# A change to a kernel

A Trainium2 kernel in raw Bass. Each change is traced through the code before it is run; then its result is given, and at the end why.

## The inputs

From the reference program:

~~~python
kernel_name = 'mk_gnn_preln_d2_gnn_r8_2c064e'
~~~

The reference program's inputs, by name, type and shape:

~~~text
x: float32 [1250, 512]
src: int32 [20000]
dst: int32 [20000]
L0_gnn_ln1_g: float32 [512]
L0_gnn_ln1_b: float32 [512]
L0_gnn_Wl: float32 [512, 512]
L0_gnn_Wr: float32 [512, 512]
L0_gnn_att: float32 [8, 64]
L0_gnn_gat_bias: float32 [512]
L0_gnn_ln2_g: float32 [512]
L0_gnn_ln2_b: float32 [512]
L0_gnn_W1: float32 [512, 2048]
L0_gnn_b1: float32 [2048]
L0_gnn_W2: float32 [2048, 512]
L0_gnn_b2: float32 [512]
L1_gnn_ln_g: float32 [3, 512]
L1_gnn_ln_b: float32 [3, 512]
L1_gnn_W: float32 [3, 512, 512]
L1_gnn_b: float32 [3, 512]
~~~

## The kernel

This version passes the check below. Parts that the changes do not touch are left out, as marked.

~~~python
from contextlib import ExitStack
import concourse.bass as bass
from concourse import mybir
ALU = mybir.AluOpType
ACT = mybir.ActivationFunctionType
AX = mybir.AxisListType
F32 = mybir.dt.float32
BF16 = mybir.dt.bfloat16
FP16 = mybir.dt.float16
I32 = mybir.dt.int32
F32R = mybir.dt.float32r
P = 128
# ... lines 13 to 15 left out
LN_EPS = 1e-5
SLOPE = 0.2
class Count:
    def __init__(self, sem):
        self.sem, self.value = sem, 0
    def up(self, by=1):
        self.value += by
        return self.sem, by
    def now(self):
        return self.sem, self.value
def over(ap, axis, n):
    shape = list(ap.shape)
    shape.insert(axis, n)
    return ap.unsqueeze(axis).broadcast_to(shape)
# ... lines 30 to 33 left out
def build(nc, ins, out):
    N, D = ins["x"].shape
    E = ins["src"].shape[0]
    HEADS, C = ins["L0_gnn_att"].shape
    F = ins["L0_gnn_W1"].shape[1]
    LAYERS = ins["L1_gnn_W"].shape[0]
    NB = -(-N // P)
    NP = NB * P
    LAST = N - (NB - 1) * P
    KC = D // P
    FC = F // P
    EP = 125
    EJ = E // EP
    LOW = 32
    HIGH = NP // LOW
# ... lines 49 to 51 left out
    NG = (E + NB * (PAIR - 1)) // PAIR
    NC = 2 * NG
# ... lines 54 to 61 left out
    TW = D + HEADS
    ZRING = 2
    QUAD = 2 * PAIR
    LINEAR_TILES = 512 // (2 * HEADS)
    COUNT_AT = 5 * 512
    W1_PARTS = 2 * KC
    BATCH, QUARTET = 16, 4
    BATCHES = EJ // BATCH
    VECTORS = KC * (4 + 2 * LAYERS) + FC
    TWO = 2
    NG2 = NB // TWO
    DIGITS_BY_VECTOR = LOW // 2
    assert NB == 10 and E == EP * EJ and EJ % BATCH == 0 and N <= 2048 and N < PACK and SG * SK == NC and NP % LOW == 0
    with ExitStack() as ctx:
        sem = lambda n: ctx.enter_context(nc.semaphore(n))
        count = lambda n: Count(sem(n))
# ... lines 78 to 80 left out
        bank = ctx.enter_context(nc.psum_tensor("bank", [P, 8, 512], F32))
# ... lines 82 to 89 left out
        columns = sb("columns", [P, VECTORS])
        b2 = sb("b2", [P, D])
        eps = sb("eps", [P, 1])
        zero = sb("zero", [P, 1])
        state = sb("state", [P, NB, D])
# ... lines 95 to 98 left out
        SLOTS = NB + 2
        stat = sb("stat", [P, SLOTS, 6])
        moments = sb("moments", [P, SLOTS, 2])
        deviation = sb("deviation", [P, SLOTS, 1])
# ... lines 103 to 121 left out
            def take(self, *shape, dt=F32):
                size = 1
                for n in shape:
                    size *= n
                words = size if dt in (F32, I32) else -(-size // 2)
                at = self.room(words)
                ap = self.base[:, at:at + words]
                if dt is not F32:
                    ap = ap.bitcast(dt)
                if len(shape) > 1:
                    names = " ".join(f"a{i}" for i in range(len(shape)))
                    ap = ap.rearrange(f"p ({names}) -> p {names}", **{f"a{i}": n for i, n in enumerate(shape)})
                return ap
# ... lines 135 to 144 left out
        plan = Plan(W1_AT - EARLY, W1_AT)
        iota_node = plan.take(NP, dt=FP16)
        gat_bias = plan.take(D)
# ... lines 148 to 154 left out
        att_relu = plan.take(D)
        ident_half = plan.take(P, dt=BF16)
        local_half = plan.take(NC, dt=BF16)
        x_in = Plan(0).take(NB, D)
        plan = Plan(0, W1_AT - EARLY)
        xr_hi, xr_lo = plan.rounded("xr_hi", NB, D), plan.rounded("xr_lo", NB, D)
        linear = plan.rounded("linear", NB, 2, HEADS)
        after_right = plan.at
# ... lines 163 to 169 stand in the diff
        ranked = Plan(W1_AT).take(HIGH * EJ)
        in_counts = lambda: Plan(0, NB * NP, counts[:, :, :].rearrange("p b n -> p (b n)"))
        sort = in_counts()
        digit = sort.take(EJ, dt=BF16)
        digits = sort.take(HIGH, EJ, dt=BF16)
        match = sort.take(HIGH * EJ, dt=BF16)
        running = sort.take(HIGH * EJ, dt=BF16)
        src_in, dst_in, digit_i = sort.take(EJ, dt=I32), sort.take(EJ, dt=I32), sort.take(EJ, dt=I32)
        place, quotient = sort.take(EJ), sort.take(EJ)
        place_hi, place_lo, src_half, dst_half = [sort.take(EJ, dt=FP16) for _ in range(4)]
        iota_four = sort.take(max(NC, EJ), QUARTET, dt=FP16)
        total, shifted, per_digit, base_of = [sort.take(HIGH) for _ in range(4)]
# ... lines 182 to 187 left out
        products = [ranked[:, side * KC * D:(side + 1) * KC * D] for side in range(2)]
# ... lines 189 to 191 left out
        plan = Plan(after_right, W1_AT - EARLY)
# ... lines 193 to 198 left out
        plan = in_counts()
# ... lines 200 to 213 left out
        plan = Plan(0, after_right)
# ... lines 215 to 222 left out
        plan = Plan(agg_at, W1_AT - EARLY)
# ... lines 224 to 228 left out
        plan = Plan(FC * D, W1_AT)
# ... lines 230 to 247 left out
        plan = Plan(W1_AT)
# ... lines 249 to 252 left out
        plan = Plan(0, W1_AT)
        hw_hi = [plan.rounded(f"hw_hi{i}", NB, D) for i in range(2)]
        hw_lo = [plan.rounded(f"hw_lo{i}", NB, D) for i in range(2)]
        plan = Plan(second_at, W1_AT)
# ... lines 257 to 262 left out
        R0 = slice(0, EP)
        H8 = slice(0, HEADS)
        edge_view = lambda ap: ap.rearrange("(p j) -> p j", j=EJ)
        w_view = lambda ap: ap.rearrange("(k p) n -> p k n", p=P)
# ... lines 267 to 269 left out
        for name, n in (("L0_gnn_ln1_g", KC), ("L0_gnn_ln1_b", KC), ("L0_gnn_ln2_g", KC), ("L0_gnn_ln2_b", KC),
                        ("L1_gnn_ln_g", KC * LAYERS), ("L1_gnn_ln_b", KC * LAYERS), ("L0_gnn_b1", FC)):
            vectors[name] = at
            vector_rows.append((name, at, n))
            at += n
        assert at == VECTORS
# ... lines 276 to 290 stand in the diff
        ROWS_AT = {5: 3, 7: 4, 9: 5, 11: 6, FC + 4: 7, FC + 6: 8, FC + 8: 9}
        TURN_AT = {n + 2: b for n, b in ROWS_AT.items()}
        SMALL_AT = {n + 3: b for n, b in ROWS_AT.items()}
# ... lines 294 to 300 left out
        w2_part = lambda f: max(i for i, f0 in enumerate(W2_PARTS) if f0 <= f)
        def place_of(b, halves):
            g = group_of(b)
            q = b - GROUPS[g][0]
            return halves[g % 2][:, :, q * P:(q + 1) * P]
# ... lines 306 to 312 stand in the diff
        d_again = [sem(f"again{i}_in") for i in range(DEPTH)]
# ... lines 314 to 320 stand in the diff
        x_averaged, x_rooted, x_scaled = ([count(f"{name}_{nth}") for nth in ("first", "second")] for name in ("x_averaged", "x_rooted", "x_scaled"))
        once_normed = count("once_normed")
        averaged, rooted = count("averaged"), count("rooted")
        att_split, att_weighted, att_folded = count("att_split"), count("att_weighted"), count("att_folded")
# ... lines 325 to 330 stand in the diff
        sources_kept, linear_added, targets_kept = count("sources_kept"), count("linear_added"), count("targets_kept")
        scores_laid, scores_turned, ends_laid, ends_summed = count("scores_laid"), count("scores_turned"), count("ends_laid"), count("ends_summed")
        carries_laid, carries_spread, shifted_down, exp_ready = count("carries_laid"), count("carries_spread"), count("shifted_down"), count("exp_ready")
        exp_turned, agg_zero, weights_ready = count("exp_turned"), count("agg_zero"), count("weights_ready")
# ... lines 335 to 343 left out
        most_ready, most_turned, flag_ready, counts_rounded = count("most_ready"), count("most_turned"), count("flag_ready"), count("counts_rounded")
        first_h, rows3_ready, rows3_turned, rows3_moved, trans_hi_ready, trans_lo_ready = count("first_h"), count("rows3_ready"), count("rows3_turned"), count("rows3_moved"), count("trans_hi_ready"), count("trans_lo_ready")
        w_hi_ready, w_lo_ready, conv_projected, hw_hi_ready, hw_ready = count("w_hi_ready"), count("w_lo_ready"), count("conv_projected"), count("hw_hi_ready"), count("hw_ready")
        aggregated, agg_taken, rows_final = count("aggregated"), count("agg_taken"), count("rows_final")
# ... lines 348 to 356 stand in the diff
                    src = src.rearrange("l d -> (l d)")
# ... lines 358 to 363 stand in the diff
            for b in range(NB):
                s.wait_ge(tile_ready.sem, 2 * b + 1)
                s.dma_start(left_table[b * P:(b + 1) * P, :], tile[2 * (b % 2)]).then_inc(d_tile[b % 2], 16)
            w1_rows = w_view(ins["L0_gnn_W1"])
            for i in range(W1_PARTS):
                k, half = i // 2, slice(i % 2 * F // 2, (i % 2 + 1) * F // 2)
                s.wait_ge(tile_summed.sem, 2 * (NG // W1_PARTS * i + 1))
                s.dma_start(w1[:, k, half], w1_rows[:, k, half]).then_inc(d_w1, 16)
            w2_rows = w_view(ins["L0_gnn_W2"])
            s.wait_ge(tile_summed.sem, NC)
# ... lines 374 to 377 left out
            for b in range(NB):
# ... lines 379 to 381 left out
                s.dma_start(x_again[0:n, :], ins["x"][b * P:b * P + n, :]).then_inc(d_x2, 16)
            s.wait_ge(hidden_done.sem, 2 * FC)
            s.dma_start(w_first, w_view(ins["L1_gnn_W"][0, :, :])).then_inc(d_layer_w, 16)
            s.wait_ge(hidden_done.sem, len(steps))
            for i in range(LAYERS):
                s.dma_start(layer_bias[:, i, :], spread(ins["L1_gnn_b"][i, :])).then_inc(d_layer_b, 16)
            for i in range(1, LAYERS):
                s.wait_ge(w_lo_ready.sem, SPLITS * i)
                s.dma_start(w_raw, w_view(ins["L1_gnn_W"][i, :, :])).then_inc(d_layer_w, 16)
            for b in range(NB):
                n = rows_in(b)
# ... lines 393 to 399 stand in the diff
            s.wait_ge(d_bias, 32)
            s.wait_ge(d_w1, 16 * W1_PARTS)
            s.wait_ge(d_layer_b, 16 * LAYERS)
# ... lines 403 to 408 stand in the diff
                   allow_small_or_imprecise_dtypes=True).then_inc(*digits_low.up())
            g.memset(ident[:, :], 0.0).then_inc(*go.up())
            g.memset(ones[:, :], 1.0).then_inc(*go.up())
            g.wait_ge(*go.now())
            g.affine_select(out=ident[:, :], in_=ident[:, :], compare_op=ALU.not_equal, fill=1.0,
                            base=0, pattern=[[-1, P]], channel_multiplier=1)
# ... lines 415 to 446 stand in the diff
                    g.indirect_dma_start(out=gathered[n % DEPTH][:, i, :], out_offset=None, in_=left_table,
                                         in_offset=bass.IndirectOffsetOnAxis(ap=src_of[:, c:c + 1], axis=0)).then_inc(landed[n % DEPTH], 16)
# ... lines 449 to 473 left out
        def tensor(t):
            def turn(rows_ap, psum, done):
                for k in range(KC):
                    ins_ = t.transpose(bank[:, psum, k * P:(k + 1) * P], rows_ap[:, k * P:(k + 1) * P], ident[:, :])
                ins_.then_inc(*done.up())
            def projections():
                def turn_block(b):
                    t.wait_ge(twice_normed.sem, b + 1)
                    if b < 2:
                        t.wait_ge(columns_ready.sem, 1)
# ... lines 484 to 487 left out
                yield
                for b in range(NB):
                    if b + 1 < NB:
                        turn_block(b + 1)
# ... lines 492 to 510 stand in the diff
                        t.wait_ge(batch_hot.sem, n + 1)
                    for psum, rows in ((6, pick_dst[n % 3]), (7, pick_src[n % 2])):
                        ins_ = t.matmul(bank[0:out_rows, psum, 0:width], rows[R0, at[0], 0:out_rows, at[1]], pick_col[n % 2][R0, at[0], 0:width, at[1]],
# ... lines 514 to 520 stand in the diff
                t.matmul(bank[R0, 6, 0:radix], earlier[R0, R0], per_digit[R0, 0:radix], start=False, stop=True).then_inc(*digit_starts.up())
            t.wait_ge(constants.sem, 1)
# ... lines 523 to 538 stand in the diff
                ins_ = t.transpose(flat[:, k * P:(k + 1) * P], key_rows[:, k, :], ident[:, :])
            ins_.then_inc(*keys_turned.up())
            def spread_local(m):
# ... lines 542 to 545 left out
                for q in range(QUAD // P):
                    c = QUAD // P * m + q
                    ins_ = t.matmul(bank[:, 4 + m % 2, q * P:(q + 1) * P], local_half[:, c:c + 1].broadcast_to([P, P]), ident_half, start=True, stop=True)
                ins_.then_inc(*local_spread.up())
            def add_right(n):
# ... lines 551 to 553 left out
                for i in range(2):
                    mine = hot_t[n // 2 % 2][:, (n % 2 * 2 + i) * P:(n % 2 * 2 + i + 1) * P]
                    for part in (xr_hi, xr_lo):
                        ins_ = t.matmul(bank[:, 2 * (n % ZRING) + i, :], mine, part[:, bass.ds(at, 1), :].rearrange("p b n -> p (b n)"),
                                        start=False, stop=(part is xr_lo), skip_group_check=True)
                ins_.then_inc(*rows_added.up())
                for i in range(2):
# ... lines 561 to 565 left out
                    ins_ = t.matmul(bank[:, 6 + c // LINEAR_TILES % 2, at_column:at_column + 2 * HEADS], mine,
# ... lines 567 to 572 left out
            for k in range(2 * ZRING):
                ins_ = t.matmul(bank[:, k, :], iota_node[:, 0:P], iota_node[:, 0:512], start=True, stop=True)
# ... lines 575 to 581 left out
            for k in range(SK):
                ins_ = t.transpose(flat[:, k * P:(k + 1) * P], score_rows[:, k, :], ident[:, :])
# ... lines 584 to 589 left out
            for k in range(SK):
                ins_ = t.transpose(flat[:, k * P:(k + 1) * P], turned[:, k * P:(k + 1) * P], ident[:, :])
            ins_.then_inc(*exp_turned.up())
            for n in range(NG):
# ... lines 594 to 608 left out
                for i in range(2):
# ... lines 610 to 612 left out
                    for at in range(0, NP, 512):
                        end = min(NP, at + 512)
                        ins_ = t.matmul(flat[:, COUNT_AT + at:COUNT_AT + end], low_hot[n // 2 % 2][:, :, c % QUARTET], code_hot[c % 4][:, at:end],
# ... lines 616 to 628 left out
            def hidden_product(n):
# ... lines 630 to 636 left out
                for i, (a, b, k) in enumerate(terms):
                    ins_ = t.matmul(bank[:, s, 0:cols], a[:, k, :], b[:, k, 0:cols], start=(i == 0), stop=(i == len(terms) - 1))
                ins_.then_inc(*hidden_done.up())
            def output_product(n):
# ... lines 641 to 643 left out
                for q, b in enumerate(GROUPS[g]):
# ... lines 645 to 649 left out
                    for i, (a, w) in enumerate(three((hidden_hi[s], hidden_lo[s]), (w2_hi[s], w2_lo[s]))):
                        ins_ = t.matmul(bank[0:rows, 2 + q, :], a[:, q * P:q * P + rows], w, start=(f == 0 and i == 0), stop=(f == FC - 1 and i == 2))
# ... lines 652 to 672 left out
            def project_of(i, b):
# ... lines 674 to 679 left out
                for n, (a, w, k) in enumerate(terms):
                    ins_ = t.matmul(bank[:, 6 + s, :], a[:, k, :], w[:, k, :], start=(n == 0), stop=(n == len(terms) - 1))
# ... lines 682 to 685 left out
            def convolutions(exact):
                def aggregate(i, b, first, end):
# ... lines 688 to 693 left out
                    for s in range(first, end):
                        t.wait_ge(hw_ready.sem, i * NB + s + 1)
                        for part in (hw_hi, hw_lo):
# ... lines 697 to 699 left out
                            ins_ = t.matmul(bank[0:n, r % SUMS3, :], lhs, rhs, start=(s == 0 and part is hw_hi), stop=(s == NB - 1 and part is hw_lo))
# ... lines 701 to 751 left out
        def scalar(a):
            def roots(n):
                for _ in range(n):
                    k = rooted.value
                    a.wait_ge(averaged.sem, k + 1)
                    a.activation(deviation[:, k % SLOTS, :], moments[:, k % SLOTS, 1:2], ACT.Sqrt, bias=eps[:, :]).then_inc(*rooted.up())
            def move_turned(dest, psum, gain, offset):
                for k in range(KC):
                    ins_ = a.activation(dest[:, k, :], bank[:, psum, k * P:(k + 1) * P], ACT.Identity,
                                        bias=column(offset[0], offset[1] + k), scale=column(gain[0], gain[1] + k))
                return ins_
            def one_hot(out_ap, gap_ap, iota_ap, minus_ap):
                a.activation(gap_ap, iota_ap, ACT.Abs, bias=minus_ap).then_inc(*ao.up())
                a.wait_ge(*ao.now())
                return a.activation(out_ap, gap_ap, ACT.Relu, bias=ones[0:iota_ap.shape[0], 0:1], scale=-1.0)
            def projections():
# ... lines 768 to 774 stand in the diff
                for b in range(NB):
                    if b + 1 < NB:
                        evict_block(b + 1)
                        yield
                    for side in range(2):
                        n = 2 * b + side
                        for k in range(KC - 1):
                            yield
                        a.wait_ge(projected.sem, n + 1)
                        if b >= 2 and side == 0:
# ... lines 785 to 797 stand in the diff
                a.activation(x_scale[:, nth, blocks], x_moments[:, nth, blocks, 1], ACT.Sqrt, bias=eps[:, :]).then_inc(*x_rooted[nth].up())
            def x_norm(nth, g):
                a.wait_ge(x_scaled[nth].sem, g + 1)
                for b in range(g * TWO, (g + 1) * TWO):
                    scale, shift = x_scale[:, nth, b:b + 1], x_shift[:, nth, b:b + 1]
                    if nth == 0:
# ... lines 804 to 812 stand in the diff
                    x_root(0, t)
                if 0 <= t - 1 < NG2:
                    x_norm(0, t - 1)
                if 0 <= t - 2 < NG2:
# ... lines 817 to 824 stand in the diff
                a.activation(gap_t, bank[:, 4 + m % 2, :], ACT.Abs, bias=minus_own[:, :]).then_inc(*ao.up())
                if m >= 2:
                    a.wait_ge(rows_added.sem, 2 * (m - 1))
                    a.wait_ge(linear_added.sem, 2 * (m - 1))
                a.wait_ge(*ao.now())
# ... lines 830 to 1026 left out
        def vector(v):
# ... lines 1028 to 1033 left out
            def normalise(k, out_ap, rows_ap):
                v.wait_ge(rooted.sem, k + 1)
                v.reciprocal(rstd[:, k % SLOTS, :], deviation[:, k % SLOTS, :]).then_inc(*vo.up())
                v.wait_ge(*vo.now())
                return v.tensor_scalar(out_ap, rows_ap, moments[:, k % SLOTS, 0:1], rstd[:, k % SLOTS, :], ALU.subtract, ALU.mult)
            def divide(result, raw, value, by):
                v.tensor_scalar(raw, value, 1.0 / by, -(by - 1) / 2.0 / by, ALU.mult, ALU.add).then_inc(*vo.up())
                v.wait_ge(*vo.now())
                return v.tensor_scalar(result, raw, ROUND, ROUND, ALU.add, ALU.subtract)
            def by_digit(ap, radix):
                return ap[R0, 0:radix * EJ].rearrange("p (k j) -> p k j", j=EJ)
            def count_digits(radix):
# ... lines 1046 to 1053 stand in the diff
                v.tensor_copy(total[R0, 0:radix], s3[:, :, EJ - 1]).then_inc(*vo.up())
                v.tensor_copy(shifted[R0, 1:radix], s3[:, 0:radix - 1, EJ - 1]).then_inc(*vo.up())
                v.wait_ge(*vo.now())
                v.tensor_tensor(per_digit[R0, 0:radix], total[R0, 0:radix], shifted[R0, 0:radix], ALU.subtract).then_inc(*digit_counts.up())
            def start_digits(radix):
                v.wait_ge(*digit_counts.now())
                v.wait_ge(digit_starts.sem, digit_counts.value)
                return v.scalar_tensor_tensor(base_of[R0, 0:radix], bank[R0, 6, 0:radix], -1.0, shifted[R0, 0:radix], ALU.add, ALU.subtract)
# ... lines 1062 to 1072 stand in the diff
                    v.tensor_reduce(is_run[:, :], ident[:, :].rearrange("p (g h) -> p g h", h=HEADS), AX.X, ALU.add)
                    v.tensor_copy(ident_half, ident[:, :]).then_inc(*vo.up())
                    v.tensor_copy(to_rows[:, :].rearrange("q (g h) -> q g h", h=HEADS), over(ident[0:HEADS, 0:HEADS], 1, SG))
                v.wait_ge(*vo.now())
                divide(place_hi[R0, :], quotient[R0, :], place[R0, :], by).then_inc(*vo.up())
                v.wait_ge(*vo.now())
                v.scalar_tensor_tensor(place_lo[R0, :], place_hi[R0, :], -float(by), place[R0, :], ALU.mult, ALU.add).then_inc(*vo.up())
            def hot_batches(nth, out_rows, width, row, col):
# ... lines 1081 to 1083 left out
                v.wait_ge(constants.sem, 1)
                first, end = nth * BATCHES, (nth + 1) * BATCHES
                for n in range(first, end + 1):
                    if n < end:
                        if n >= 3:
                            v.wait_ge(picked.sem, n - 2)
                        v.tensor_tensor(pick_dst[n % 3][R0, :, 0:out_rows, :], numbers(out_rows), by_four(row, n, out_rows), ALU.is_equal).then_inc(*hot_once.up())
                    if n > first:
                        hot = pick_dst[(n - 1) % 3][R0, :, 0:out_rows, :]
                        v.wait_ge(hot_src.sem, n)
                        v.tensor_tensor(hot, hot, by_four(dst_half, n - 1, out_rows), ALU.mult).then_inc(*batch_hot.up())
                    if n < end:
                        if n >= 2:
                            v.wait_ge(picked.sem, n - 1)
                        v.tensor_tensor(pick_col[n % 2][R0, :, 0:width, :], numbers(width), by_four(col, n, width), ALU.is_equal).then_inc(*hot_columns.up())
                        v.wait_ge(hot_once.sem, n + 1)
                        v.tensor_tensor(pick_src[n % 2][R0, :, 0:out_rows, :], pick_dst[n % 3][R0, :, 0:out_rows, :], by_four(src_half, n, out_rows), ALU.mult).then_inc(*hot_src.up())
            def x_average(nth, g):
# ... lines 1102 to 1109 stand in the diff
                    ins_ = v.bn_aggr(x_moments[:, nth, b, :], stat[:, b, :])
                ins_.then_inc(*x_averaged[nth].up())
            def x_rows_scale(nth, g):
                blocks = slice(g * TWO, (g + 1) * TWO)
                v.wait_ge(x_rooted[nth].sem, g + 1)
# ... lines 1115 to 1126 stand in the diff
                        x_rows_scale(0, t - 1)
                    if 0 <= t - 2 < NG2:
# ... lines 1129 to 1138 stand in the diff
                v.memset(block_before[:, 0:1], 0.0).then_inc(*vo.up())
                v.wait_ge(*vo.now())
                v.tensor_copy(block_before[:, 1:NB], block_end[:, 0:NB - 1]).then_inc(*vo.up())
# ... lines 1142 to 1144 left out
                v.tensor_scalar(block_n, block_n, 1.0, float(PAIR - 1), ALU.max, ALU.add).then_inc(*vo.up())
# ... lines 1146 to 1148 left out
                v.tensor_tensor_scan(pair_end, pairs, pairs, 0.0, ALU.add, ALU.max).then_inc(*vo.up())
# ... lines 1150 to 1155 left out
                v.tensor_tensor(b3, b3, over(shift[R0, :], 2, HPB), ALU.add).then_inc(*vo.up())
                p3 = passed.rearrange("p (g b) -> p g b", b=NB - 1)
                v.tensor_tensor(p3, over(pair_at[:, 1:NB], 1, NG), over(iota[:, 0:NG], 2, NB - 1), ALU.is_le).then_inc(*vo.up())
                v.wait_ge(*vo.now())
                v.tensor_reduce(block_f, p3, AX.X, ALU.add).then_inc(*vo.up())
                v.wait_ge(*vo.now())
                v.tensor_copy(block_of[:, :], block_f[0:1, :]).then_inc(*vo.up())
            for k in range(DIGITS_BY_VECTOR):
                v.memset(digits[:, k, :], float(k)).then_inc(*vo.up())
            v.wait_ge(d_edges, 32)
            v.tensor_scalar(digit_i[R0, :], dst_in[R0, :], LOW - 1, None, ALU.bitwise_and).then_inc(*vo.up())
            v.tensor_copy(src_half[R0, :], src_in[R0, :]).then_inc(*vo.up())
# ... lines 1168 to 1175 stand in the diff
            v.wait_ge(picked.sem, BATCHES)
            v.tensor_copy(digit_i[R0, :], bank[R0, 6, 0:EJ]).then_inc(*vo.up())
            v.tensor_scalar(dst_half[R0, :], bank[R0, 6, 0:EJ], 1.0, None, ALU.add).then_inc(*vo.up())
            v.wait_ge(*vo.now())
            v.tensor_scalar(digit_i[R0, :], digit_i[R0, :], LOW.bit_length() - 1, None, ALU.arith_shift_right).then_inc(*vo.up())
            v.tensor_copy(src_half[R0, :], bank[R0, 7, 0:EJ]).then_inc(*vo.up())
            v.wait_ge(*vo.now())
            v.tensor_copy(digit[R0, :], digit_i[R0, :]).then_inc(*vo.up())
            count_digits(HIGH)
            start_digits(HIGH).then_inc(*base_ready.up())
# ... lines 1186 to 1477 left out
            first = []
# ... lines 1479 to 1562 left out
~~~

## The check

Each version is built for the chip and then run in the instruction-level simulator with its race detector on. The run must end, and the outputs must be finite and agree with the reference within bounds. A version can fail by a data race, a semaphore race, a deadlock, NaN or inf, wrong values, a read of memory that it has not written, or a refusal by the build. The simulator fills memory that was never written with NaN and refuses most reads of bytes that still belong to an earlier tile. The race detector takes semaphore waits and drains, with what follows from them, as order. Queue order serves between TensorE's matmuls and transposes, except in the row-tile case below; on another engine it does not order a compute instruction's write after an earlier compute instruction's read, whatever the distance. It also counts as data races, when nothing orders them, two engines on one PSUM bank and 32-partition quadrant, reads included; two matmuls from different row tiles of one tiling mode into one bank and quadrant; and two Pool instructions in which different Q7 cores both read or both write the same 16 partitions, the cores being counted from each operand's start partition. A wait on an engine's compute instruction covers its earlier compute instructions. Most reads of SBUF or PSUM bytes last written under another tensor's name are refused, padding included.

## Change 1, to the kernel above

~~~diff
--- before.py
+++ after.py
@@ -163,7 +163,7 @@
         w_left = plan.take(KC, D)
         w_right = plan.take(KC, D)
         trans = [plan.take(KC, P) for _ in range(3)]
-        wa = plan.take(2, KC, HEADS)
+        wa = plan.take(KC, 2, HEADS)
         att_linear = plan.take(D)
         tile = [plan.take(TW) for _ in range(4)]
         scratch = plan.take(NG * (NB - 1) + NG + 4 * NC)
@@ -276,15 +276,13 @@
         column = lambda name, k: columns[:, vectors[name] + k:vectors[name] + k + 1]
         rows_in = lambda b: min(P, N - b * P)
         STEPS = NB + NB * 2 * KC
-        NORM_STEPS = [2, 4, 6, 6, 6]
-        LOW_STEPS, COLUMN_STEPS, HIGH_STEPS = 20, 10, 12
-        PLACE_STEPS = STEPS - sum(NORM_STEPS) - LOW_STEPS - COLUMN_STEPS - HIGH_STEPS
-        SPLIT_FIRST = (sum(NORM_STEPS) + LOW_STEPS - 1) // (2 * KC + 1)
+        NORM_STEPS = [6, 18, 3, 3, 0]
+        COUNT_STEPS, LOW_STEPS, HIGH_STEPS = 24, 24, 18
+        PLACE_STEPS = STEPS - COUNT_STEPS - LOW_STEPS - HIGH_STEPS
+        SPLIT_FIRST = (COUNT_STEPS + LOW_STEPS - 1) // (2 * KC + 1)
         def advance(program, steps):
             for _ in range(steps):
                 next(program, None)
-        def beside(program, steps, j):
-            advance(program, (j + 1) * steps // EJ - j * steps // EJ)
         steps = [(g, f) for g in range(len(GROUPS)) for f in range(FC)]
         LAST_STEP = len(steps) - 1
         group_of = lambda b: next(g for g, blocks in enumerate(GROUPS) if b in blocks)
@@ -306,7 +304,8 @@
         def three(one, other):
             (one_hi, one_lo), (other_hi, other_lo) = one, other
             return (one_hi, other_hi), (one_lo, other_hi), (one_hi, other_lo)
-        d_edges, d_x, d_vectors, d_wide = sem("edges_in"), sem("x_in"), sem("vectors_in"), sem("att_in")
+        d_edges, d_vectors, d_wide = sem("edges_in"), sem("vectors_in"), sem("att_in")
+        d_x = [sem(f"x{t}_in") for t in range(NG2)]
         d_w, d_bias, d_w1 = sem("w_in"), sem("bias_in"), sem("w1_in")
         d_tile = [sem(f"tile{i}_out") for i in range(2)]
         d_gather = [sem(f"left{i}_in") for i in range(DEPTH)]
@@ -314,7 +313,7 @@
         d_w2 = [sem(f"w2_{i}_in") for i in range(len(W2_PARTS) - 1)]
         d_x2, d_layer_w, d_layer_b, d_out = sem("x_again_in"), sem("layer_w_in"), sem("layer_b_in"), sem("rows_out")
         vo, ao, to, go = count("vector_order"), count("scalar_order"), count("tensor_order"), count("gpsimd_order")
-        padded, constants, digits_low, digits_high = count("pad_zero"), count("constants"), count("digits_low"), count("digits_high")
+        padded, constants, digits_low, digits_high, eps_ready, matched = count("pad_zero"), count("constants"), count("digits_low"), count("digits_high"), count("eps_ready"), count("matched")
         vectors_turned, columns_ready = count("vectors_turned"), count("columns_ready")
         digit_counts, digit_starts, base_ready, block_sums = count("digit_counts"), count("digit_starts"), count("base_ready"), count("block_sums")
         hot_once, hot_columns, hot_src, batch_hot, picked = count("hot_once"), count("hot_columns"), count("hot_src"), count("batch_hot"), count("picked")
@@ -325,6 +324,7 @@
         right_hi, right_split = count("right_hi"), count("right_split")
         twice_normed, biased = count("twice_normed"), count("biased")
         x_turned, trans_ready, projected, tile_ready = count("x_turned"), count("trans_ready"), count("projected"), count("tile_ready")
+        rows_kept, att_projected = count("rows_kept"), count("att_projected")
         slots_ready, keys_laid, keys_turned, keys_copied = count("slots_ready"), count("keys_laid"), count("keys_turned"), count("keys_copied")
         halves_ready, z_primed, local_spread, hot_t_ready = count("halves_ready"), count("z_primed"), count("local_spread"), count("hot_t_ready")
         seeded, rows_added, rows_weighted, pair_scored = count("seeded"), count("rows_added"), count("rows_weighted"), count("pair_scored")
@@ -348,9 +348,13 @@
         def sync(s):
             s.dma_start(src_in[R0, :], edge_view(ins["src"])).then_inc(d_edges, 16)
             s.dma_start(dst_in[R0, :], edge_view(ins["dst"])).then_inc(d_edges, 16)
-            s.dma_start(x_in[:, 0:NB - 1, :], ins["x"][0:(NB - 1) * P, :].rearrange("(b p) d -> p b d", p=P)).then_inc(d_x, 16)
-            s.wait_ge(padded.sem, 1)
-            s.dma_start(x_in[0:LAST, NB - 1, :], ins["x"][(NB - 1) * P:N, :]).then_inc(d_x, 16)
+            def load_x(t):
+                for b in range(t * TWO, (t + 1) * TWO):
+                    if b == NB - 1:
+                        s.wait_ge(padded.sem, 1)
+                    s.dma_start(x_in[0:rows_in(b), b, :], ins["x"][b * P:b * P + rows_in(b), :]).then_inc(d_x[t], 16)
+            for t in range(NG2 - 1):
+                load_x(t)
             for name, at, n in vector_rows:
                 src = ins[name]
                 if len(src.shape) == 2:
@@ -358,6 +362,7 @@
                 s.dma_start(columns_in[at:at + n, :], src.rearrange("(k p) -> k p", p=P)).then_inc(d_vectors, 16)
             s.dma_start(att_linear, spread(ins["L0_gnn_att"].rearrange("h c -> (h c)"))).then_inc(d_wide, 16)
             s.dma_start(w_left, w_view(ins["L0_gnn_Wl"])).then_inc(d_w, 16)
+            load_x(NG2 - 1)
             s.dma_start(w_right, w_view(ins["L0_gnn_Wr"])).then_inc(d_w, 16)
             s.dma_start(gat_bias, spread(ins["L0_gnn_gat_bias"])).then_inc(d_bias, 16)
             s.dma_start(b2[:, :], spread(ins["L0_gnn_b2"])).then_inc(d_bias, 16)
@@ -393,7 +398,8 @@
                 s.wait_ge(rows_final.sem, b + 1)
                 s.dma_start(out[b * P:b * P + n, :], state[0:n, b, :]).then_inc(d_out, 16)
             s.wait_ge(d_edges, 32)
-            s.wait_ge(d_x, 32)
+            for t in range(NG2):
+                s.wait_ge(d_x[t], 32)
             s.wait_ge(d_vectors, 16 * len(vector_rows))
             s.wait_ge(d_wide, 16)
             s.wait_ge(d_w, 32)
@@ -403,6 +409,8 @@
             s.wait_ge(d_layer_w, 16 * LAYERS)
             s.wait_ge(d_out, 16 * NB)
         def gpsimd(g):
+            g.memset(eps[:, :], LN_EPS).then_inc(*eps_ready.up())
+            g.wait_ge(*eps_ready.now())
             g.memset(x_in[PAD_FROM:P, NB - 1, :], 0.0).then_inc(*padded.up())
             g.wait_ge(*padded.now())
             g.iota(digits[:, DIGITS_BY_VECTOR:LOW, :], [[1, LOW - DIGITS_BY_VECTOR], [0, EJ]], base=DIGITS_BY_VECTOR, channel_multiplier=0,
@@ -415,32 +423,26 @@
             g.affine_select(out=earlier, in_=ones[:, :], compare_op=ALU.is_ge, fill=0.0,
                             base=-1, pattern=[[1, P]], channel_multiplier=-1)
             g.iota(iota[:, :], [[1, max(NC, EJ)]], base=0, channel_multiplier=0, allow_small_or_imprecise_dtypes=True)
-            g.memset(eps[:, :], LN_EPS)
             g.memset(zero[:, :], 0.0)
             g.iota(minus_own[:, :], [[0, 1]], base=0, channel_multiplier=-1, allow_small_or_imprecise_dtypes=True)
             g.iota(iota_four, [[1, max(NC, EJ)], [0, QUARTET]], base=0, channel_multiplier=0, allow_small_or_imprecise_dtypes=True)
             g.iota(iota_node, [[1, NP]], base=0, channel_multiplier=0, allow_small_or_imprecise_dtypes=True).then_inc(*constants.up())
             g.iota(digits[:, LOW:HIGH, :], [[1, HIGH - LOW], [0, EJ]], base=LOW, channel_multiplier=0,
                    allow_small_or_imprecise_dtypes=True).then_inc(*digits_high.up())
-            g.wait_ge(d_w, 32)
-            g.wait_ge(att_split.sem, 1)
-            for p, w in zip(products, (w_left, w_right)):
-                g.tensor_tensor(p.rearrange("p (k n) -> p k n", n=D), w, over(att_linear, 1, KC), ALU.mult).then_inc(*att_weighted.up())
             g.wait_ge(d_bias, 32)
             def split_right(b):
                 g.wait_ge(right_hi.sem, b + 1)
                 g.tensor_tensor(xr_lo[:, b, :], tile[2 * (b % 2) + 1][:, 0:D], as_float(xr_hi[:, b, :]), ALU.subtract)
                 g.tensor_tensor(linear[:, b, 1, :], tile[2 * (b % 2) + 1][:, D:TW], as_float(linear[:, b, 0, :]), ALU.subtract).then_inc(*right_split.up())
-            steps_done = 0
-            for b in range(NB):
-                g.wait_ge(twice_normed.sem, b + 1)
-                g.tensor_tensor(state[:, b, :], state[:, b, :], gat_bias, ALU.add).then_inc(*biased.up())
-                if b % TWO == TWO - 1:
-                    steps_done += NORM_STEPS[b // TWO]
-                while right_split.value < (steps_done - 1) // (2 * KC + 1):
+            def add_bias(first, end):
+                for b in range(first, end):
+                    g.wait_ge(twice_normed.sem, b + 1)
+                    g.tensor_tensor(state[:, b, :], state[:, b, :], gat_bias, ALU.add).then_inc(*biased.up())
+            for nth, (bias_end, split_end) in enumerate(((2 * TWO, SPLIT_FIRST), (NB, NB))):
+                g.wait_ge(matched.sem, nth + 1)
+                add_bias(biased.value, bias_end)
+                while right_split.value < split_end:
                     split_right(right_split.value)
-            while right_split.value < NB:
-                split_right(right_split.value)
             def gather(landed, n):
                 for i in range(2):
                     c = 2 * n + i
@@ -492,19 +494,24 @@
                         yield
                     for side, w in enumerate((w_left, w_right)):
                         t.wait_ge(trans_ready.sem, b + 1)
-                        t.wait_ge(d_w, 32)
+                        t.wait_ge(d_w, 16 * (side + 1))
                         if b:
-                            t.wait_ge(tile_ready.sem, 2 * (b - 1) + side + 1)
+                            t.wait_ge(rows_kept.sem, 2 * (b - 1) + side + 1)
                         for k in range(KC):
-                            t.matmul(bank[:, 2 + side, :], trans[b % 3][:, k, :], w[:, k, :], start=(k == 0), stop=(k == KC - 1))
+                            ins_ = t.matmul(bank[:, 2 + side, :], trans[b % 3][:, k, :], w[:, k, :], start=(k == 0), stop=(k == KC - 1))
                             if k < KC - 1:
                                 yield
-                        t.wait_ge(att_folded.sem, 2)
-                        for k in range(KC):
-                            ins_ = t.matmul(bank[:, 4 + side, 0:HEADS], trans[b % 3][:, k, :], wa[:, side, k, :], start=(k == 0), stop=(k == KC - 1))
                         ins_.then_inc(*projected.up())
-                        yield
-            def pick(nth, out_rows, width, between):
+                        if side == 0:
+                            yield
+                    t.wait_ge(att_folded.sem, 2)
+                    if b >= 2:
+                        t.wait_ge(tile_ready.sem, 2 * (b - 1))
+                    for k in range(KC):
+                        ins_ = t.matmul(bank[:, 4 + b % 2, 0:2 * HEADS], trans[b % 3][:, k, :], wa[:, k, :, :].rearrange("p i h -> p (i h)"), start=(k == 0), stop=(k == KC - 1))
+                    ins_.then_inc(*att_projected.up())
+                    yield
+            def pick(nth, out_rows, width):
                 for j in range(EJ):
                     n, at = nth * BATCHES + j // BATCH, (j % BATCH // QUARTET, j % QUARTET)
                     if j % BATCH == 0:
@@ -514,7 +521,6 @@
                                         start=(j == 0), stop=(j == EJ - 1))
                     if j % BATCH == BATCH - 1:
                         ins_.then_inc(*picked.up())
-                    between(j)
             def digit_sums(radix):
                 t.wait_ge(digit_counts.sem, 1 + (radix == HIGH))
                 t.matmul(bank[R0, 6, 0:radix], ones[R0, R0], shifted[R0, 0:radix], start=True, stop=False)
@@ -523,16 +529,17 @@
             t.wait_ge(d_vectors, 16 * len(vector_rows))
             t.transpose(bank[:, 7, 0:VECTORS], columns_in[0:VECTORS, :], ident[0:VECTORS, 0:VECTORS]).then_inc(*vectors_turned.up())
             projecting = projections()
+            advance(projecting, COUNT_STEPS)
             digit_sums(LOW)
-            advance(projecting, sum(NORM_STEPS) + LOW_STEPS)
-            pick(0, EP, EJ, lambda j: beside(projecting, COLUMN_STEPS, j))
+            advance(projecting, LOW_STEPS)
+            pick(0, EP, EJ)
             advance(projecting, HIGH_STEPS)
             digit_sums(HIGH)
             t.wait_ge(base_ready.sem, 1)
             t.wait_ge(columns_ready.sem, 1)
             t.matmul(bank[:, 7, 0:HIGH], ones[R0, :], total[R0, 0:HIGH], start=True, stop=True).then_inc(*block_sums.up())
             advance(projecting, PLACE_STEPS)
-            pick(1, P, NC, lambda j: None)
+            pick(1, P, NC)
             t.wait_ge(keys_laid.sem, 1)
             t.wait_ge(tile_ready.sem, 2 * NB)
             for k in range(SK):
@@ -768,7 +775,7 @@
                 def evict_block(b):
                     a.wait_ge(x_turned.sem, b + 1)
                     if b >= 3:
-                        a.wait_ge(projected.sem, 2 * (b - 3) + 2)
+                        a.wait_ge(att_projected.sem, b - 2)
                     move_turned(trans[b % 3], b % 2, ("L0_gnn_ln1_g", 0), ("L0_gnn_ln1_b", 0)).then_inc(*trans_ready.up())
                 evict_block(0)
                 yield
@@ -785,13 +792,17 @@
                             a.wait_ge(d_tile[b % 2], 16 * (b // 2))
                         if b >= 2 and side == 1:
                             a.wait_ge(right_split.sem, b - 1)
-                        a.activation(tile[n % 4][:, 0:D], bank[:, 2 + side, :], ACT.Copy)
-                        a.activation(tile[n % 4][:, D:TW], bank[:, 4 + side, 0:HEADS], ACT.Copy).then_inc(*tile_ready.up())
-                        if side:
-                            a.wait_ge(*tile_ready.now())
-                            a.activation(xr_hi[:, b, :], tile[n % 4][:, 0:D], ACT.Copy)
-                            a.activation(linear[:, b, 0, :], tile[n % 4][:, D:TW], ACT.Copy).then_inc(*right_hi.up())
-                        yield
+                        a.activation(tile[n % 4][:, 0:D], bank[:, 2 + side, :], ACT.Copy).then_inc(*rows_kept.up())
+                        if side == 0:
+                            yield
+                    a.wait_ge(*rows_kept.now())
+                    a.activation(xr_hi[:, b, :], tile[n % 4][:, 0:D], ACT.Copy)
+                    a.wait_ge(att_projected.sem, b + 1)
+                    for side in range(2):
+                        a.activation(tile[(2 * b + side) % 4][:, D:TW], bank[:, 4 + b % 2, side * HEADS:(side + 1) * HEADS], ACT.Copy).then_inc(*tile_ready.up())
+                    a.wait_ge(*tile_ready.now())
+                    a.activation(linear[:, b, 0, :], tile[n % 4][:, D:TW], ACT.Copy).then_inc(*right_hi.up())
+                    yield
             def x_root(nth, g):
                 blocks = slice(g * TWO, (g + 1) * TWO)
                 a.wait_ge(x_averaged[nth].sem, g + 1)
@@ -804,9 +815,8 @@
                         a.activation(state[:, b, :], x_in[:, b, :], ACT.Relu, bias=shift, scale=scale).then_inc(*once_normed.up())
                     else:
                         a.activation(x_in[:, b, :], state[:, b, :], ACT.Identity, bias=shift, scale=scale).then_inc(*twice_normed.up())
-            a.wait_ge(vectors_turned.sem, 1)
-            a.activation(columns[:, :], bank[:, 7, 0:VECTORS], ACT.Copy).then_inc(*columns_ready.up())
-            a.wait_ge(*columns_ready.now())
+            a.wait_ge(eps_ready.sem, 1)
+            a.activation(deviation[:, 0, :], eps[:, :], ACT.Sqrt).then_inc(*ao.up())
             projecting = projections()
             for t in range(NG2 + 3):
                 if t < NG2:
@@ -817,8 +827,11 @@
                     x_root(1, t - 2)
                 if 0 <= t - 3 < NG2:
                     x_norm(1, t - 3)
+                    if t == 3:
+                        a.wait_ge(vectors_turned.sem, 1)
+                        a.activation(columns[:, :], bank[:, 7, 0:VECTORS], ACT.Copy).then_inc(*columns_ready.up())
+                        a.wait_ge(*columns_ready.now())
                     advance(projecting, NORM_STEPS[t - 3])
-            advance(projecting, LOW_STEPS)
             advance(projecting, STEPS)
             def target_hots(m):
                 a.wait_ge(local_spread.sem, m + 1)
@@ -1046,8 +1059,8 @@
                 s3 = by_digit(running, radix)
                 v.wait_ge((digits_high if radix == HIGH else digits_low).sem, 1)
                 v.wait_ge(*vo.now())
-                v.tensor_tensor(by_digit(match, radix), over(digit[R0, :], 1, radix), digits[R0, 0:radix, :], ALU.is_equal).then_inc(*vo.up())
-                v.wait_ge(*vo.now())
+                v.tensor_tensor(by_digit(match, radix), over(digit[R0, :], 1, radix), digits[R0, 0:radix, :], ALU.is_equal).then_inc(*matched.up())
+                v.wait_ge(*matched.now())
                 v.tensor_tensor_scan(running[R0, 0:radix * EJ], match[R0, 0:radix * EJ], match[R0, 0:radix * EJ], 0.0, ALU.add, ALU.max).then_inc(*vo.up())
                 v.memset(shifted[R0, 0:1], 0.0).then_inc(*vo.up())
                 v.wait_ge(*vo.now())
@@ -1062,11 +1075,21 @@
             def place_edges(radix, by):
                 r3 = by_digit(ranked, radix)
                 v.wait_ge(*vo.now())
-                v.tensor_tensor(r3, by_digit(running, radix), over(base_of[R0, 0:radix], 2, EJ), ALU.add).then_inc(*vo.up())
-                v.wait_ge(*vo.now())
-                v.tensor_tensor(r3, r3, by_digit(match, radix), ALU.mult).then_inc(*vo.up())
-                v.wait_ge(*vo.now())
-                v.tensor_reduce(place[R0, :], r3.rearrange("p k j -> p j k"), AX.X, ALU.add).then_inc(*vo.up())
+                if radix == HIGH:
+                    for k in range(radix):
+                        ins_ = v.scalar_tensor_tensor(r3[:, k, :], by_digit(running, radix)[:, k, :], base_of[R0, k:k + 1], by_digit(match, radix)[:, k, :], ALU.add, ALU.mult)
+                    ins_.then_inc(*vo.up())
+                else:
+                    v.tensor_tensor(r3, by_digit(running, radix), over(base_of[R0, 0:radix], 2, EJ), ALU.add).then_inc(*vo.up())
+                    v.wait_ge(*vo.now())
+                    v.tensor_tensor(r3, r3, by_digit(match, radix), ALU.mult).then_inc(*vo.up())
+                n = radix
+                while n > 1:
+                    half = n // 2
+                    v.wait_ge(*vo.now())
+                    out_ap = r3[:, 0:half, :] if n > 2 else place[R0, :].unsqueeze(1)
+                    v.tensor_tensor(out_ap, r3[:, 0:half, :], r3[:, n - half:n, :], ALU.add).then_inc(*vo.up())
+                    n -= half
                 if radix == HIGH:
                     v.wait_ge(constants.sem, 1)
                     v.tensor_reduce(is_head[:, :], ident[:, :].rearrange("p (g h) -> p h g", h=HEADS), AX.X, ALU.add)
@@ -1102,8 +1125,8 @@
                 for b in range(g * TWO, (g + 1) * TWO):
                     if nth:
                         v.wait_ge(once_normed.sem, b + 1)
-                    elif b == 0:
-                        v.wait_ge(d_x, 32)
+                    elif b % TWO == 0:
+                        v.wait_ge(d_x[g], 32)
                     v.bn_stats(stat[:, b, :], (state if nth else x_in)[:, b, :]).then_inc(*vo.up())
                 v.wait_ge(*vo.now())
                 for b in range(g * TWO, (g + 1) * TWO):
@@ -1115,12 +1138,15 @@
                 v.reciprocal(x_scale[:, nth, blocks], x_scale[:, nth, blocks]).then_inc(*vo.up())
                 v.wait_ge(*vo.now())
                 v.scalar_tensor_tensor(x_shift[:, nth, blocks], x_moments[:, nth, blocks, 0], -1.0, x_scale[:, nth, blocks], ALU.mult, ALU.mult).then_inc(*x_scaled[nth].up())
-            def before_projections():
-                v.wait_ge(d_wide, 16)
-                v.tensor_scalar(att_relu, att_linear, 1.0 - SLOPE, None, ALU.mult).then_inc(*vo.up())
-                v.wait_ge(*vo.now())
-                v.tensor_scalar(att_linear, att_linear, SLOPE, None, ALU.mult).then_inc(*att_split.up())
-                for t in range(NG2 + 3):
+            def fold_weights(side, w):
+                v.wait_ge(d_w, 16 * (side + 1))
+                v.wait_ge(*att_split.now())
+                p = products[side]
+                v.tensor_tensor(p.rearrange("p (k n) -> p k n", n=D), w, over(att_linear, 1, KC), ALU.mult).then_inc(*att_weighted.up())
+                v.wait_ge(*att_weighted.now())
+                v.tensor_reduce(wa[:, :, side, :], p.rearrange("p (k h c) -> p k h c", k=KC, c=C), AX.X, ALU.add).then_inc(*att_folded.up())
+            def norm_x(first, end):
+                for t in range(first, end):
                     if t < NG2:
                         x_average(0, t)
                     if 0 <= t - 1 < NG2:
@@ -1129,10 +1155,6 @@
                         x_average(1, t - 2)
                     if 0 <= t - 3 < NG2:
                         x_rows_scale(1, t - 3)
-                    if t == 3:
-                        for side in range(2):
-                            v.wait_ge(att_weighted.sem, side + 1)
-                            v.tensor_reduce(wa[:, side, :, :].rearrange("p k h -> p (k h)"), products[side].rearrange("p (r c) -> p r c", c=C), AX.X, ALU.add).then_inc(*att_folded.up())
             def pad_blocks():
                 v.wait_ge(block_sums.sem, 1)
                 v.tensor_copy(block_end, bank[:, 7, 0:HIGH].rearrange("p (b q) -> p b q", q=HPB)[:, :, HPB - 1]).then_inc(*vo.up())
@@ -1168,8 +1190,16 @@
             v.tensor_copy(dst_half[R0, :], dst_in[R0, :]).then_inc(*vo.up())
             v.wait_ge(*vo.now())
             v.tensor_copy(digit[R0, :], digit_i[R0, :]).then_inc(*vo.up())
+            norm_x(0, 4)
+            v.wait_ge(d_wide, 16)
+            v.tensor_scalar(att_relu, att_linear, 1.0 - SLOPE, None, ALU.mult).then_inc(*vo.up())
+            v.wait_ge(*vo.now())
+            v.tensor_scalar(att_linear, att_linear, SLOPE, None, ALU.mult).then_inc(*att_split.up())
+            fold_weights(0, w_left)
+            fold_weights(1, w_right)
+            norm_x(4, 5)
             count_digits(LOW)
-            before_projections()
+            norm_x(5, NG2 + 3)
             start_digits(LOW).then_inc(*vo.up())
             place_edges(LOW, EJ)
             hot_batches(0, EP, EJ, place_hi, place_lo)
~~~

### Trace

1. The hunks in order.
 - `wa` becomes (KC, 2, HEADS), the same size.
 - The step constants change, `COUNT_STEPS` is new and `beside` goes.
 - `d_x` becomes five semaphores. `eps_ready`, `matched`, `rows_kept` and `att_projected` are new.
 - Sync gets `load_x`, with the last pair issued between `w_left` and `w_right`. The final waits follow.
 - Pool: the `eps` memset moves first, the product multiplies leave, and bias and split run in two batches behind `matched`.
 - Tensor: `d_w` is waited at 16*(side+1), and the attention matmul is merged into bank 4 + b%2, 2*HEADS columns. `pick` loses `between`.
 - Scalar: eviction is split into rows and attention columns, an early Sqrt is added, and the columns copy moves to t == 3.
 - Vector: `matched` is added, `place_edges` becomes a tree, `fold_weights` and `norm_x` are new, and the x wait is per pair.

2. `wa`. `fold_weights` writes `wa[:, :, side, :]` as (k, h) from `p k h c` reduced over c. The matmul reads `wa[:, k, :, :]` as (i h), which is contiguous in the new layout. Side 0 takes columns 0..HEADS, side 1 the next HEADS. Scalar copies `side * HEADS:(side + 1) * HEADS`. The layouts agree.

3. Step counts. Bank 2+side is written 512 wide, so D = 512, KC = 4 and STEPS = 10 + 80 = 90. The new tensor generator yields, per block, one turn (nine in all), 3+1 on side 0, and 3 plus one after the attention product on side 1. With the first yield that is 90. Block b ends at call 10 + 9b. Scalar matches. 24+24+18 = 66, and PLACE is 24.

4. Can the new order lock?
 - Tensor's first 24 calls reach block 2, side 0, with turn 3 needing `twice_normed` 4. Scalar gives that at t = 4, from vector `norm_x(4, 5)`, which precedes `count_digits(LOW)`.
 - Scalar's calls after t = 4 are 6+18 = 24, so `projected` 5 is reached and no `right_split` wait yet.
 - At t = 6 it reaches call 30, past call 28, which needs `right_split` 1. Pool gives that after `matched` 1 and `twice_normed` 4, both available.
 - SPLIT_FIRST = 47 // 9 = 5, needing `right_hi` 5, at call 46. Tensor has 48 calls before `pick(0)`. `matched` 2 comes after `pick(0)`, which itself needs no later split.
 - In the last batch Pool splits 5..9 after `matched` 2, with tensor's remaining calls proceeding. No cycle appears.

5. PSUM. Bank 4 + b%2 is rewritten for b = 2 after `tile_ready` 2, which both copies of block 0 reach. Block 9 waits for 16, the count after block 7. Banks 2 and 3 wait for `rows_kept` 2(b-1)+side+1: at b = 1 side 0 that is 1, at b = 9 side 1 it is 18. Both name the row copy of the previous block. `trans[b % 3]` is overwritten at b = 3 after `att_projected` 1, which follows all matmuls of block 0. These close.

6. Scalar's tile. Row copies inc `rows_kept`, column copies inc `tile_ready`. The DMA of `tile[2 * (b % 2)]` waits for 2b+1, the side 0 column copy, which comes after the row copy on that engine. `xr_hi` reads after `rows_kept.now()`, and `linear` after `tile_ready.now()`. `eps` is waited before its first scalar read.

7. `place_edges`. For radix 40 the tree runs n = 40, 20, 10, 5, 3, 2, 1. At n = 5, half = 2 adds rows 3:5 to 0:2 and leaves row 2. At n = 3 row 2 goes to row 0. At n = 2 the output is `place`. Each stage waits for `vo`. The per-k scalar `base_of[R0, k:k + 1]` is a legal [P, 1] operand. `products` share space with `ranked`, but the fold reductions are covered by later `vo` waits on the same engine.

8. The x loads. Each `d_x[t]` receives two increments of 16 and the reader waits for `v.wait_ge(d_x[g], 32)`, the full total, so no partial sum is used. The pad memset precedes the last DMA through `padded`.

9. `d_w`. Sync issues `s.dma_start(w_left, ...).then_inc(d_w, 16)`, then `load_x(NG2 - 1)`, then `s.dma_start(w_right, ...).then_inc(d_w, 16)`. Does anything hold `w_right` until `w_left` has landed? Between them stands only `s.wait_ge(padded.sem, 1)`, which a Pool memset meets. Nothing waits on `d_w`, so both transfers can be in flight on one semaphore.

10. The old readers waited for `d_w` 32, satisfied only by both. Now `t.wait_ge(d_w, 16 * (side + 1))` with side 0 waits for 16, and so does `v.wait_ge(d_w, 16 * (side + 1))` in `fold_weights(0, w_left)`. Does queue order make the first 16 belong to `w_left`? The Trainium skill's DMA page says completion is not FIFO per issuing engine, and that two DMAs in flight sharing one semaphore can let a wait for the earlier pass on the later one's increments. So 16 can be made up of a mixture of both loads' increments, while parts of `w_left` are outstanding.

11. Does another wait cover `w_left` before these reads? For tensor's first projection, `trans_ready` 1 depends on `x_turned`, `columns_ready` and the norms, none of which follows from `d_w`. For vector, `d_wide` belongs to `att_linear`, and `att_split` follows from that alone. Nothing closes it. The wait can be met by different increments, and the `w_left` read is unordered as a consequence.

12. Weighing. The shared `d_w` with a wait at 16 for two unordered DMA increments holds on every schedule as an ambiguity, whatever data happens to land. The unordered read of `w_left` is its consequence. Everything else in the printed lines closes. The forecast is a semaphore race on `d_w`, with a data race on `w_left` as the second possibility.

Verdict before the run: it fails with a semaphore race (chance of passing: 10 in 100).

### Result

The version failed with a semaphore race.

~~~text
SemaphoreRace: DVE (I-170) waits for semaphore $108 w_in >= 16, which can be met by SP (I-20459) (incremented it to 16) and also by SP (I-20463) (incremented it to 32): on hardware the wait may pass after either.
~~~

## Trying a fix

Steps 9 and 10 found this fault. The message's `w_in` is `d_w`; the DVE wait for 16 is likely `fold_weights(0, w_left)`, and the two SP increments are the two weight loads. Each load needs its own semaphore; an SP wait between them would delay `w_right`.

~~~diff
--- before.py
+++ after.py
@@ -307,5 +307,6 @@
         d_edges, d_vectors, d_wide = sem("edges_in"), sem("vectors_in"), sem("att_in")
         d_x = [sem(f"x{t}_in") for t in range(NG2)]
-        d_w, d_bias, d_w1 = sem("w_in"), sem("bias_in"), sem("w1_in")
+        d_w = [sem("w_left_in"), sem("w_right_in")]
+        d_bias, d_w1 = sem("bias_in"), sem("w1_in")
         d_tile = [sem(f"tile{i}_out") for i in range(2)]
         d_gather = [sem(f"left{i}_in") for i in range(DEPTH)]
@@ -362,7 +363,7 @@
                 s.dma_start(columns_in[at:at + n, :], src.rearrange("(k p) -> k p", p=P)).then_inc(d_vectors, 16)
             s.dma_start(att_linear, spread(ins["L0_gnn_att"].rearrange("h c -> (h c)"))).then_inc(d_wide, 16)
-            s.dma_start(w_left, w_view(ins["L0_gnn_Wl"])).then_inc(d_w, 16)
+            s.dma_start(w_left, w_view(ins["L0_gnn_Wl"])).then_inc(d_w[0], 16)
             load_x(NG2 - 1)
-            s.dma_start(w_right, w_view(ins["L0_gnn_Wr"])).then_inc(d_w, 16)
+            s.dma_start(w_right, w_view(ins["L0_gnn_Wr"])).then_inc(d_w[1], 16)
             s.dma_start(gat_bias, spread(ins["L0_gnn_gat_bias"])).then_inc(d_bias, 16)
             s.dma_start(b2[:, :], spread(ins["L0_gnn_b2"])).then_inc(d_bias, 16)
@@ -403,5 +404,6 @@
             s.wait_ge(d_vectors, 16 * len(vector_rows))
             s.wait_ge(d_wide, 16)
-            s.wait_ge(d_w, 32)
+            for side in range(2):
+                s.wait_ge(d_w[side], 16)
             s.wait_ge(d_bias, 32)
             s.wait_ge(d_w1, 16 * W1_PARTS)
@@ -495,5 +497,5 @@
                     for side, w in enumerate((w_left, w_right)):
                         t.wait_ge(trans_ready.sem, b + 1)
-                        t.wait_ge(d_w, 16 * (side + 1))
+                        t.wait_ge(d_w[side], 16)
                         if b:
                             t.wait_ge(rows_kept.sem, 2 * (b - 1) + side + 1)
@@ -1140,5 +1142,5 @@
                 v.scalar_tensor_tensor(x_shift[:, nth, blocks], x_moments[:, nth, blocks, 0], -1.0, x_scale[:, nth, blocks], ALU.mult, ALU.mult).then_inc(*x_scaled[nth].up())
             def fold_weights(side, w):
-                v.wait_ge(d_w, 16 * (side + 1))
+                v.wait_ge(d_w[side], 16)
                 v.wait_ge(*att_split.now())
                 p = products[side]
~~~

Each weight load now has one semaphore, and 16 is its whole increment, so neither tensor nor vector can pass on the other load. SP still issues both without a wait for `w_left` between them, and its final waits cover both. The patch adds one semaphore. The remaining risks are a left-out line that still names `d_w` as a single semaphore, and a second fault in the reordered code that this race hid; the recounted waits of the printed lines show none. Chance of passing: 84 in 100.

The patched version passed the check.

The run confirms that one semaphore per weight load clears the race and that no left-out line needed the single `d_w`; the patched version was not run on a chip. The patch cures the fault and gives up no overlap, for SP still issues `w_right` without waiting for `w_left`. The tensor edit, `t.wait_ge(d_w[side], 16)`, and the final waits were tested only together with the vector one.

## Why change 1 failed

The deciding rule is the message's, and the Trainium skill's DMA page agrees: completion is not FIFO per issuing engine, and increments of a later DMA can fill an earlier one's count. In the passing kernel both loads also shared `d_w`, but its readers waited for the full total, which only both can give. A chip would be harmed: the multiply or matmul could read a partly landed `w_left` (this kernel not run on a chip).

The trace in hindsight. The forecast was right, for the right cause. Steps 9 and 10 decided it, and step 11 found no other wait that covers `w_left`.

Step 3 is false in one place: "Block b ends at call 10 + 9b" gives 91 for b = 9. That block has no turn before it, so it ends at call 90, which is STEPS.

The unordered read of `w_left`, named second, is gone in the patched version. Its simulator pass also leaves no deadlock or PSUM conflict found there in what steps 4 and 5 traced. Step 11 rested partly on left-out lines of `turn_block` for what precedes `trans_ready`.

To carry over. When a change lowers a wait from the full total to one load's share so that a reader can start earlier, check whether another DMA on the same semaphore can be in flight together with that load; if one can, the share does not say which load has landed.
